# A change to a kernel

A Trainium2 kernel in raw Bass. Each change is traced through the code before it is run; then its result is given, and at the end why.

## The inputs

From the reference program:

~~~python
kernel_name = 'mk_flamingo_gated_d2_seqx_r2_8d3599'
~~~

The reference program's inputs, by name, type and shape:

~~~text
x: float32 [8, 512, 512]
ctx_1024: float32 [8, 77, 512]
g_xattn: float32 [2]
g_ffn: float32 [2]
L0_xattn_Wq: float32 [512, 512]
L0_xattn_bq: float32 [512]
L0_xattn_Wk: float32 [512, 512]
L0_xattn_bk: float32 [512]
L0_xattn_Wv: float32 [512, 512]
L0_xattn_bv: float32 [512]
L0_xattn_Wo: float32 [512, 512]
L0_xattn_bo: float32 [512]
L0_ffn_router_w: float32 [512, 8]
L0_ffn_router_b: float32 [8]
L0_ffn_routed_w1: float32 [8, 512, 256]
L0_ffn_routed_w3: float32 [8, 512, 256]
L0_ffn_routed_w2: float32 [8, 256, 512]
L0_ffn_shared_w1: float32 [2, 512, 256]
L0_ffn_shared_w3: float32 [2, 512, 256]
L0_ffn_shared_w2: float32 [2, 256, 512]
L1_ffn_w1: float32 [2048, 512]
L1_ffn_conv_w: float32 [2048, 1, 3]
L1_ffn_conv_b: float32 [2048]
L1_ffn_w2: float32 [512, 2048]
~~~

## The kernel

This version passes the check below. Parts that the changes do not touch are left out, as marked.

~~~python
from contextlib import ExitStack
import concourse.bass as bass
from concourse import mybir
F32 = mybir.dt.float32
FR = mybir.dt.float32r
BF16 = mybir.dt.bfloat16
I32 = mybir.dt.int32
U32 = mybir.dt.uint32
ALU = mybir.AluOpType
ACT = mybir.ActivationFunctionType
AX = mybir.AxisListType
ds = bass.ds
P = 128
MAGIC = 12582912.0
PASSES = ((0, 0), (0, 1), (1, 0))
# ... lines 16 to 19 left out
def flamingo(nc, x, ctx, ctxT, gates, wqT, wkT, wvT, woT, bq, bk, bv, bo, router_w, router_b,
             w13, w2e, w1T, conv_w, conv_b, w2T, out):
    B, C, D = ctx.shape
    T = x.shape[0]
    S = T // B
    KD = D // P
    NT = T // P
    TB = S // P
    HD = 32
    H = D // HD
    HG = P // HD
    NG = H // HG
    E = router_w.shape[2]
    NE = w13.shape[0]
    NSH = NE - E
    HID = w13.shape[3] // 2
# ... lines 36 to 54 left out
    with ExitStack() as top:
        def keep(name, shape, dt):
            return top.enter_context(nc.sbuf_tensor(name, shape, dt))
# ... lines 58 to 66 left out
        n.B = B
        n.C = C
        n.D = D
# ... lines 70 to 72 left out
        n.HD = HD
        n.HG = HG
# ... lines 75 to 81 left out
        n.NG = NG
        n.NSH = NSH
        n.NT = NT
        n.S = S
# ... lines 86 to 129 left out
        n.w1q = keep("w1q", [P, KD, DH], FR)
# ... lines 131 to 136 left out
def hold(eng, sem, value, passed):
    eng.wait_ge(sem, value)
    eng.sem_inc(passed, 1)
def attention(nc, n):
    B, C, D, S, KD, NT, TB, HD, H, HG, NG, E = n.B, n.C, n.D, n.S, n.KD, n.NT, n.TB, n.HD, n.H, n.HG, n.NG, n.E
# ... lines 142 to 148 stand in the diff
        def sem(name, c=ctx):
            return c.enter_context(nc.semaphore(name))
        wq = sb("wq", [P, 2, KD, D], FR)
# ... lines 152 to 159 stand in the diff
        rb = sb("rb", [P, E], F32)
        half = sb("minus_half", [P, 2], F32)
        eps = sb("eps", [P, 2], F32)
        with ExitStack() as c1:
            wraw = sb("wraw", [P, 4, KD, D], F32, c1)
            wkv = sb("wkv", [P, 2, 2, KD, D], FR, c1)
            craw = sb("craw", [P, KD, B * C], F32, c1)
            cts = sb("cts", [P, 2, KD, B * C], FR, c1)
            bk_s = sb("bk_s", [P, NG], F32, c1)
            bv_s = sb("bv_s", [C, D], F32, c1)
# ... lines 170 to 187 left out
            def _(sp):
# ... lines 189 to 191 left out
                sp.dma_start(bq_s[:], n.bq).then_inc(small_in, 16)
                sp.dma_start(bk_s[:], n.bk).then_inc(small_in, 16)
                sp.dma_start(bv_s[:], n.bv.partition_broadcast(C)).then_inc(small_in, 16)
                sp.dma_start(bo_s[:], n.bo.partition_broadcast(P)).then_inc(small_in, 16)
                sp.dma_start(rb[:], n.router_b.partition_broadcast(P)).then_inc(small_in, 16)
                sp.dma_start(graw[:], n.gates.partition_broadcast(P)).then_inc(small_in, 16)
                sp.dma_start(rw[:], n.router_w).then_inc(small_in, 16)
            @block.gpsimd
# ... lines 200 to 206 stand in the diff
                                   pattern=[[-1, P]], channel_multiplier=1)
            @block.scalar
            def _(act):
                for s, h, (q, v) in zip(srcs, his, loaded):
                    act.wait_ge(q, v)
                    act.activation(h, s, ACT.Copy).then_inc(hi_done, 1)
# ... lines 213 to 215 left out
            def _(dve):
                def lo(i):
                    dve.wait_ge(hi_done, i + 1)
                    dve.wait_ge(loaded[i][0], loaded[i][1])
                    dve.tensor_tensor(los[i], srcs[i], his[i].bitcast(F32), ALU.subtract).then_inc(lo_done, 1)
# ... lines 221 to 223 left out
                use = 0
                for half_b in range(2):
                    for m in range(NG):
                        dve.wait_ge(kv_full, use + 1)
                        bs = slice(half_b * B // 2, (half_b + 1) * B // 2)
                        dve.tensor_scalar(kc[:, bs, m, :],
                                          kv_ps[use % 4][:, 0:B // 2 * C].rearrange("p (b c) -> p b c", c=C),
                                          bk_s[:, m:m + 1], None, ALU.add).then_inc(kv_free, 1)
                        use += 1
                for b in range(B):
                    dve.wait_ge(kv_full, use + 1)
                    dve.tensor_tensor(vc[:, b], kv_ps[use % 4][0:C, :], bv_s[:], ALU.add).then_inc(kv_free, 1)
# ... lines 236 to 241 left out
            def _(pe):
                use = 0
                pe.wait_ge(lo_done, 2)
                N = B // 2 * C
                for half_b in range(2):
                    for m in range(NG):
                        if use >= 4:
                            pe.wait_ge(kv_free, use - 3)
                        for k in range(KD):
                            for pa, pb in PASSES:
                                mm = pe.matmul(kv_ps[use % 4][:, 0:N], wkv[:, 0, pa, k, m * P:(m + 1) * P],
                                               cts[:, pb, k, half_b * N:(half_b + 1) * N],
                                               start=(k == 0 and (pa, pb) == PASSES[0]),
                                               stop=(k == KD - 1 and (pa, pb) == PASSES[-1]))
                        mm.then_inc(kv_full, 1)
                        use += 1
                pe.wait_ge(lo_done, 3)
                for bb in range(B):
                    pe.wait_ge(kv_free, use - 3)
                    for k in range(KD):
                        for pa, pb in PASSES:
                            mm = pe.matmul(kv_ps[use % 4][0:C, :], cts[:, pa, k, bb * C:(bb + 1) * C],
                                           wkv[:, 1, pb, k, :],
                                           start=(k == 0 and (pa, pb) == PASSES[0]),
                                           stop=(k == KD - 1 and (pa, pb) == PASSES[-1]))
                    mm.then_inc(kv_full, 1)
                    use += 1
# ... lines 269 to 275 stand in the diff
        xres = sb("xres", [P, 2, D], F32)
        x1 = sb("x1", [P, 2, D], F32)
        xn2 = sb("xn2", [P, 2, D], F32)
        x2T = sb("x2T", [P, KD, W2], F32)
        st1 = sb("st1", [P, 2, 6], F32)
# ... lines 281 to 287 left out
        mx = sb("mx", [P, 2, H], F32)
        sm = sb("sm", [P, 2, H], F32)
        ri = sb("ri", [P, 2, H], F32)
        s_ps = ctx.enter_context(nc.psum_tensor("s_ps", [P, NG, 512], F32))
        t_ps = ctx.enter_context(nc.psum_tensor("t_ps", [P, 2, 512], F32))
        m_ps = ctx.enter_context(nc.psum_tensor("m_ps", [P, 2, 512], F32))
# ... lines 294 to 303 left out
        t_full = sem("t_full")
        t_hi = sem("t_hi")
        x_free = sem("x_free")
        p_free = sem("p_free")
        n_free = sem("n_free")
        m_full = sem("m_full")
        m_hi = sem("m_hi")
        m_free = sem("m_free")
        s_full = sem("s_full")
        s_sub = sem("s_sub")
        mx_done = sem("mx_done")
        e_done = sem("e_done")
# ... lines 316 to 338 stand in the diff
            return s * (front + first + back) + (front - back)
        def t_base(s):
            return before(s, 2 * NG, 2, 2)
        def m_base(s):
            return before(s, 0, 2, 6)
        def plan(mid, back, front):
            t = (["x0", "x1"] if front else []) + ([("p", 0, g) for g in range(NG)] if mid else []) \
                + (["n0", "n1"] if back else []) + ([("p", 1, g) for g in range(NG)] if mid else [])
# ... lines 347 to 354 stand in the diff
        def _(sp):
            def run(s, b, mid, back, front, par=None):
                par = s % 2 if par is None else par
                if front:
                    if not (isinstance(s, int) and s < 0):
                        sp.wait_ge(xn_done, (s + 1) * 2)
                    sp.dma_start(xin[:], tile_rows2(n.x, s + 1)).then_inc(x_in, 16)
# ... lines 362 to 368 stand in the diff
                        sp.dma_start(n.tile_rows(n.xn2_d, (s - 1) * 2 + j), xn2[:, j]).then_inc(xn2_out, 16)
            def tile_rows2(t, s):
                return n.tile_rows(t, s * 2, 2)
            for q in (ctx_in, small_in, *w_in, hi_done, lo_done, cleared, tanh_done, kv_full, kv_free):
                sp.sem_clear(q)
# ... lines 374 to 377 left out
        def _(pool):
            def rstd(mv_sem, count, mv, ve, rs, out_sem, tmp_count):
                pool.wait_ge(mv_sem, count)
                pool.tensor_tensor(ve[:], mv[:, :, 1], eps[:], ALU.add).then_inc(rs_tmp, 1)
                pool.wait_ge(rs_tmp, tmp_count)
                pool.tensor_tensor(rs[:], ve[:], half[:], ALU.pow).then_inc(out_sem, 1)
            def run(s, b, mid, back, front, par=None):
                par = s % 2 if par is None else par
                tmp = before(s, 0, 1, 1)
                if front:
                    rstd(mv1_done, s * 2 + 4, mv1, ve1, rs1, rs1_done, tmp + 1)
                if back:
                    pool.wait_ge(xres_in, s * 16)
                    for j in range(2):
                        pool.tensor_tensor(xres[:, j], xres[:, j], bo_t[:], ALU.add).then_inc(xb_done, 1)
                if mid:
                    normalise(s, 0)
                if back:
                    rstd(mv2_done, s * 2, mv2, ve2, rs2, rs2_done, tmp + (2 if front else 1))
                if mid:
                    normalise(s, 1)
            def normalise(s, j):
                pool.wait_ge(ri_done, s * 2 + j + 1)
                pool.tensor_tensor(prob[:, j], prob[:, j], ri[:, j].unsqueeze(2).to_broadcast([P, H, C]),
# ... lines 402 to 404 left out
        def _(act):
            def hi(full, count, done, dst, src):
                act.wait_ge(full, count)
                act.activation(dst, src, ACT.Copy).then_inc(done, 1)
            def run(s, b, mid, back, front, par=None):
# ... lines 410 to 420 stand in the diff
                    act.activation(dst, t_ps[0:parts, i % 2].rearrange("p (a b) -> p a b", b=P), ACT.Copy).then_inc(done, 1)
                def exps(j):
                    for pair in range(2):
                        act.wait_ge(s_sub, s * 4 + 2 * j + pair + 1)
                        g = slice(pair * H // 2, (pair + 1) * H // 2)
                        act.activation(prob[:, j, g], prob[:, j, g], ACT.Exp, scale=n.SCALE).then_inc(e_done, 1)
                if mid:
                    exps(0)
                if back:
                    for i, u in enumerate(("o0", "o1")):
# ... lines 431 to 457 stand in the diff
            def run(s, b, mid, back, front, par=None):
# ... lines 459 to 474 stand in the diff
                    dve.tensor_tensor(xT[:, 1, :, part], t_ps[:, t[f"x{j}"] % 2].rearrange("p (a b) -> p a b", b=P),
# ... lines 476 to 496 stand in the diff
                        dve.bn_stats(st[:, j], src_of(j)).then_inc(st_done, 1)
                    for j in range(2):
                        hold(dve, st_done, base + j + 1, n.passed_dve)
                        dve.bn_aggr(mv[:, j], st[:, j]).then_inc(done, 1)
# ... lines 501 to 505 left out
                if front:
                    dve.wait_ge(rs1_done, s + 2)
                    for j in range(2):
                        dve.tensor_scalar(xn[:, j], xin[:, j], mv1[:, j, 0:1], rs1[:, j:j + 1], ALU.subtract,
                                          ALU.mult).then_inc(xn_done, 1)
                if back:
                    for i, u in enumerate(("o0", "o1")):
                        dve.wait_ge(m_hi, hb + i + 1)
                        dve.tensor_tensor(oT[:, 1, 2 * i:2 * i + 2], m_ps[:, m[u] % 2].rearrange("p (a b) -> p a b", b=W2),
                                          oT[:, 0, 2 * i:2 * i + 2].bitcast(F32), ALU.subtract).then_inc(m_free, 1)
# ... lines 516 to 521 left out
                if back:
                    dve.wait_ge(xb_done, s * 2)
                    if not (isinstance(s, int) and s <= 1):
                        dve.wait_ge(x1_out, (s - 1) * 32)
                    for j in range(2):
                        u = f"w{j}"
                        dve.wait_ge(m_full, mb + m[u] + 1)
                        dve.scalar_tensor_tensor(out=x1[:, j], in0=m_ps[:, m[u] % 2], scalar=tg[:, 0:1], in1=xres[:, j],
                                                 op0=ALU.mult, op1=ALU.add).then_inc(m_free, 1)
                    if not mid:
                        x1_stats()
                if mid:
# ... lines 534 to 541 stand in the diff
                        dve.wait_ge(xn2_out, (s - 1) * 32)
# ... lines 543 to 564 stand in the diff
                        dve.tensor_tensor(logits[:, ds((s - 1) * 2 + j, 1), :].rearrange("p o e -> p (o e)"),
                                          m_ps[:, m[u] % 2, 0:E], rb[:], ALU.add).then_inc(m_free, 1)
            whole(dve, run)
        @block.tensor
        def _(pe):
            def run(s, b, mid, back, front, par=None):
                par = s % 2 if par is None else par
                tb, mb = t_base(s), m_base(s)
                t, m = plan(mid, back, front)
                def p_room(j, g):
                    if g >= 2:
                        pe.wait_ge(p_free, s * 2 * NG + j * NG + g - 1)
                    elif j == 0 and front:
                        pe.wait_ge(x_free, s * 2 + g + 3)
                    elif j == 1 and back:
                        pe.wait_ge(n_free, s * 2 + g - 1)
# ... lines 581 to 620 stand in the diff
                if front:
                    pe.wait_ge(xn_done, s * 2 + 4)
                    for j in range(2):
                        if isinstance(s, int) and s == 0:
                            pe.wait_ge(x_free, j + 1)
                        for k in range(KD):
                            mm = pe.transpose(t_ps[:, t[f"x{j}"] % 2, k * P:(k + 1) * P], xn[:, j, k * P:(k + 1) * P],
# ... lines 628 to 634 stand in the diff
                            for pa, pb in PASSES:
                                mm = pe.matmul(m_ps[:, m[f"w{j}"] % 2], oT[:, pa, k, j * P:(j + 1) * P], wo[:, pb, k, :],
                                               start=(k == 0 and (pa, pb) == PASSES[0]),
                                               stop=(k == KD - 1 and (pa, pb) == PASSES[-1]))
                        mm.then_inc(m_full, 1)
                if mid:
                    prob_transposes(0)
                if front:
                    pe.wait_ge(x_free, s * 2 + 4)
                    for i in range(2):
                        m_room(f"q{i}")
                        for g in range(2):
                            mt = 2 * i + g
                            for k in range(KD):
                                for pa, pb in PASSES:
                                    mm = pe.matmul(m_ps[:, m[f"q{i}"] % 2, g * W2:(g + 1) * W2],
                                                   wq[:, pa, k, mt * P:(mt + 1) * P], xT[:, pb, k, :],
                                                   start=(k == 0 and (pa, pb) == PASSES[0]),
                                                   stop=(k == KD - 1 and (pa, pb) == PASSES[-1]))
                        mm.then_inc(m_full, 1)
                if back:
                    pe.wait_ge(xn2_done, s * 2)
                    for j in range(2):
                        if mid:
                            pe.wait_ge(p_free, s * 2 * NG + j + 3)
# ... lines 660 to 662 left out
                        mm.then_inc(t_full, 1)
                    pe.wait_ge(n_free, s * 2)
# ... lines 665 to 673 left out
def experts(nc, n):
    NT, E, KD, D, KH, HID, NSH, NE = n.NT, n.E, n.KD, n.D, n.KH, n.HID, n.NSH, n.NE
# ... lines 676 to 685 left out
    with ExitStack() as ctx:
        def sb(name, shape, dt):
            return ctx.enter_context(nc.sbuf_tensor("e_" + name, shape, dt))
        def sem(name):
            return ctx.enter_context(nc.semaphore("e_" + name))
        def psum(name, shape, dt=F32):
            return ctx.enter_context(nc.psum_tensor("e_" + name, shape, dt))
# ... lines 693 to 699 left out
        before = sb("before", [P, P], BF16)
# ... lines 701 to 727 left out
        hh = sb("hh", [P, NSH, HID], F32)
# ... lines 729 to 735 left out
        s_ps = psum("s_ps", [P, 512])
# ... lines 737 to 815 left out
        def _(pool):
# ... lines 817 to 820 left out
            def split(e):
# ... lines 822 to 825 left out
                pool.tensor_tensor(w[:, ring, 1], wraw[:, par], w[:, ring, 0].bitcast(F32), ALU.subtract).then_inc(w_ready, 1)
# ... lines 827 to 836 left out
            pool.memset(before[:], 1.0).then_inc(masks, 1)
# ... lines 838 to 847 left out
            def stage(t, par, used):
# ... lines 849 to 851 left out
                pool.tensor_copy(scol[:, par], slot[:, :, ds(t, 1)].rearrange("p s o -> p (s o)")).then_inc(scol_done, 1)
# ... lines 853 to 877 left out
        def _(act):
            act.wait_ge(dif_done, 1)
            act.activation(ex[:], dif[:], ACT.Exp).then_inc(ex_done, 1)
            def shared(t, last=False):
# ... lines 882 to 887 left out
                act.activation(hT[:, 0], h_ps[:], ACT.Copy).then_inc(h_hi, 1)
# ... lines 889 to 899 left out
            def routed(r, lead, last):
# ... lines 901 to 908 left out
                act.activation(hT[:, 0, 0:KH], h_ps[:, 0:KH], ACT.Copy).then_inc(h_hi, 1)
            def x_high(g):
                act.wait_ge(x_full, g + 1)
                act.activation(xeT[:, 0], x_ps[:], ACT.Copy).then_inc(x_hi, 1)
            def y_copy(r):
# ... lines 914 to 916 left out
                act.activation(ye[:], y_ps[:], ACT.Copy).then_inc(y_copied, 1)
# ... lines 918 to 941 left out
            for e in range(NSH):
                act.wait_ge(ws_in[e], 32)
                act.activation(w[:, e, 0], wraw[:, e], ACT.Copy).then_inc(ws_hi, 1)
# ... lines 945 to 973 left out
        def _(dve):
            steps = [0]
            def then(ins):
                steps[0] += 1
                ins.then_inc(route, 1)
                dve.wait_ge(route, steps[0])
            for t in range(NT):
                ins = dve.max(top8[:, t], logits[:, t])
            then(ins)
            for t in range(NT):
                ins = dve.max_index(idx8[:, t], top8[:, t], logits[:, t])
            then(ins)
            dve.tensor_tensor(dif[:], top8[:, :, 1], top8[:, :, 0], ALU.subtract).then_inc(dif_done, 1)
            then(dve.tensor_copy(idx[:], idx8[:, :, 0:2].rearrange("p t s -> p s t")))
            dve.wait_ge(consts, 1)
            for s in range(2):
                ins = dve.tensor_tensor(hot[:, s], idx[:, s].unsqueeze(2).to_broadcast([P, NT, E]),
                                        iota_e[:].unsqueeze(1).to_broadcast([P, NT, E]), ALU.is_equal)
            then(ins)
            dve.tensor_tensor(chosen[:], hot[:, 0], hot[:, 1], ALU.add).then_inc(chosen_done, 1)
            dve.wait_ge(counted, 1)
            then(dve.tensor_copy(tot[:], r_ps[:, 1].rearrange("p (t e) -> p e t", e=E)))
            for e in range(E):
                ins = dve.tensor_tensor_scan(cum[:, e], onesf[:], tot[:, e], 0.0, ALU.mult, ALU.add)
# ... lines 998 to 1005 left out
            dve.tensor_tensor(bounds[:], first[:], least[:], ALU.subtract).then_inc(bounds_done, 1)
# ... lines 1007 to 1011 left out
            for s in range(2):
                ins = dve.tensor_tensor(sel[:, s], hot[:, s], pos[:], ALU.mult)
# ... lines 1014 to 1021 left out
            def x_low(g):
                dve.wait_ge(x_hi, g + 1)
                dve.tensor_tensor(xeT[:, 1], x_ps[:], xeT[:, 0].bitcast(F32), ALU.subtract).then_inc(x_lo, 1)
            def shared(t, lead=True, last=False):
                for i in range(NSH):
                    dve.wait_ge(sg_done, t * NSH + i + 1)
                    dve.tensor_tensor(hh[:, i], u_ps[:, i, HID:2 * HID], sg[:, i], ALU.mult).then_inc(hh_done, 1)
# ... lines 1029 to 1033 left out
                dve.tensor_tensor(hT[:, 1], h_ps[:], hT[:, 0].bitcast(F32), ALU.subtract).then_inc(h_lo, 1)
# ... lines 1035 to 1037 left out
            def add_shared(t):
# ... lines 1039 to 1042 left out
                dve.scalar_tensor_tensor(out=x2[:], in0=y_ps[:], scalar=tg[:, 2:3], in1=xr[:], op0=ALU.mult,
                                         op1=ALU.add).then_inc(x2_done, 1)
            def routed(r, last):
                g = r + NT
                dve.wait_ge(sg_done, g + NT * (NSH - 1) + 1)
                dve.tensor_tensor(hh[:, 0], u_ps[:, 0, HID:2 * HID], sg[:, 0], ALU.mult).then_inc(hh_done, 1)
# ... lines 1049 to 1051 left out
                dve.tensor_tensor(hT[:, 1, 0:KH], h_ps[:, 0:KH], hT[:, 0, 0:KH].bitcast(F32),
                                  ALU.subtract).then_inc(h_lo, 1)
            def quantise(c):
# ... lines 1055 to 1057 left out
                dve.tensor_scalar(raw, raw, inv[:, i:i + 1], MAGIC, ALU.mult, ALU.add).then_inc(fq_steps, 1)
# ... lines 1059 to 1063 left out
                dve.tensor_scalar(fq[:, c % 2], raw, MAGIC, None, ALU.subtract).then_inc(fq_steps, 1)
            for e in range(NSH):
                dve.wait_ge(ws_hi, e + 1)
                dve.tensor_tensor(w[:, e, 1], wraw[:, e], w[:, e, 0].bitcast(F32), ALU.subtract).then_inc(ws_ready, 1)
# ... lines 1068 to 1072 left out
            dve.tensor_reduce(inv[:], s_ps[:, 0:2 * NC].rearrange("p (i c) -> p i c", c=NC), AX.X, ALU.add).then_inc(mean_steps, 1)
# ... lines 1074 to 1183 left out
def fuse(nc, n):
    B, C, D, KD, NT, TB = n.B, n.C, n.D, n.KD, n.NT, n.TB
    ident, tg, gate, slot = n.ident, n.tg, n.gate, n.slot
    with ExitStack() as ctx:
        def sb(name, shape, dt=F32):
            return ctx.enter_context(nc.sbuf_tensor(name, shape, dt))
        def sem(name):
            return ctx.enter_context(nc.semaphore(name))
        def psum(name, shape):
            return ctx.enter_context(nc.psum_tensor(name, shape, F32))
# ... lines 1194 to 1220 left out
        sc = sb("sc", [P, TB])
# ... lines 1222 to 1224 left out
        t_ps = psum("f_t_ps", [P, 2, KD, P])
        s_ps = psum("f_s_ps", [P, TB, P])
# ... lines 1227 to 1246 left out
        t_full = sem("f_t_full")
        t_copied = sem("f_t_copied")
        s_full = sem("f_s_full")
# ... lines 1250 to 1262 left out
        q_done = sem("q_done")
# ... lines 1264 to 1266 left out
        def steps(eng, run, straight=3):
# ... lines 1268 to 1285 left out
        def _(sp):
            def load(b, par):
                sp.dma_start(x2[:, par], n.tile_rows(n.x2_d, b * TB, TB)).then_inc(x2_in[par], 16)
            def load_ctx(b, par):
                sp.dma_start(craw[:, par], n.ctx[ds(b, 1)].rearrange("o c d -> c (o d)")).then_inc(ctx_in[par], 16)
                sp.dma_start(ctraw[:, par], n.ctxT[:, :, ds(b * C, C)]).then_inc(ctx_in[par], 16)
            def run(s, back, mid, front, par):
                if mid:
                    if loads(s):
                        sp.wait_ge(comb, (s + 1) * 2 * TB)
                        load(s + 2, par)
                    sp.wait_ge(x3_done, (s + 1) * TB)
                    sp.dma_start(n.tile_rows(n.x3_d, s * TB, TB), x3[:]).then_inc(x3_out, 16)
                    if loads(s):
                        load_ctx(s + 2, par)
                if back:
                    sp.wait_ge(xd_done, s * TB)
                    sp.dma_start(n.tile_rows(n.xd_d, (s - 1) * TB, TB), xd[:]).then_inc(xd_out, 16)
# ... lines 1304 to 1312 left out
        def _(pool):
            def gather(b, par):
                pool.tensor_copy(ycol[:, par], slot[:, :, ds(b * TB, TB)]).then_inc(ycol_done, 1)
# ... lines 1316 to 1321 left out
            def rstd(which, mv_sem, count, out_sem, ve_count):
                pool.wait_ge(mv_sem, count)
                pool.tensor_tensor(ve[:, which], mv[:, which, :, 1], eps[:], ALU.add).then_inc(ve_done, 1)
                pool.wait_ge(ve_done, ve_count)
                pool.tensor_tensor(rs[:, which], ve[:, which], half[:], ALU.pow).then_inc(out_sem, 1)
            def run(s, back, mid, front, par):
                if loads(s):
                    hold(pool, comb, (s + 1) * 2 * TB, n.passed_pool)
                    gather(s + 2, par)
                if isinstance(s, int) and s == 0:
                    pool.dma_start(n.w1q[:].rearrange("p k f -> p (k f)"), n.w1q_d[:, :]).then_inc(fw_in, 16)
                    pool.dma_start(n.w2q[:].rearrange("p k f -> p (k f)"), n.w2q_d[:, :]).then_inc(fw_in, 16)
                if front:
                    if mid:
                        pool.wait_ge(xn_done, (s + 1) * TB)
                    rstd(0, mv1_done, (s + 2) * TB, rs1_done, s * 2 + 2 if mid else 1)
                if mid:
                    rstd(1, mv2_done, (s + 1) * TB, rs2_done, s * 2 + (3 if front else 2))
# ... lines 1340 to 1349 left out
        def _(act):
            def run(s, back, mid, front, par):
                if mid:
                    for j in range(TB):
                        act.wait_ge(t_full, s * TB + j + 1)
                        act.activation(xT[:, j], t_ps[:, j % 2], ACT.Copy).then_inc(t_copied, 1)
                if back:
                    act.wait_ge(nmr2_done, s)
                    if not (isinstance(s, int) and s == 1):
                        act.wait_ge(xd_done, (s - 1) * TB)
                    for j in range(TB):
                        act.activation(xq[:, j], x3[:, j], ACT.Identity, bias=nmr[:, 1, j:j + 1],
                                       scale=rs[:, 1, j:j + 1]).then_inc(x4_done, 1)
                if mid:
                    act.wait_ge(nm_done, s + 1)
                    for j in range(TB):
                        act.activation(pr[:, j], s_ps[:, j, 0:C], ACT.Exp, bias=nm[:, j:j + 1],
                                       accum_out=su[:, j:j + 1]).then_inc(e_done, 1)
                    act.wait_ge(p_full, s + 1)
                    act.activation(prT[:], p_ps[0:C], ACT.Copy).then_inc(p_copied, 1)
                if back:
                    act.wait_ge(sc_done, s)
                    for j in range(TB):
                        act.activation(xq[:, j], xq[:, j], ACT.Copy, bias=MAGIC, scale=sc[:, j:j + 1]).then_inc(q_done, 1)
                if front:
                    act.wait_ge(nmr1_done, s + 2)
                    for j in range(TB):
                        act.activation(xn[:, j], x1[:, 1 - par, j], ACT.Identity, bias=nmr[:, 0, j:j + 1],
                                       scale=rs[:, 0, j:j + 1]).then_inc(xn_done, 1)
            whole(act, run)
        @block.vector
        def _(dve):
# ... lines 1382 to 1389 left out
            def dequantise(s, j):
                if j == 0 and not (isinstance(s, int) and s == 1):
                    dve.wait_ge(xd_out, (s - 1) * 16)
                dve.wait_ge(q_done, (s - 1) * TB + j + 1)
                dve.tensor_scalar(xd[:, j], xq[:, j], MAGIC, dq[:, j:j + 1], ALU.subtract, ALU.mult).then_inc(xd_done, 1)
            def combine_first(o):
                for j in range(TB):
                    dve.scalar_tensor_tensor(out=y1[:, o, j], in0=y1[:, o, j], scalar=gcol[:, o, 0, j:j + 1],
                                             in1=x2[:, o, j], op0=ALU.mult, op1=ALU.add).then_inc(comb, 1)
            def combine_second(s, o):
                for j in range(TB):
                    dve.wait_ge(comb, (s + 1) * 2 * TB + j + 1)
                    dve.scalar_tensor_tensor(out=x1[:, o, j], in0=y2[:, o, j], scalar=gcol[:, o, 1, j:j + 1],
                                             in1=y1[:, o, j], op0=ALU.mult, op1=ALU.add).then_inc(comb, 1)
            def run(s, back, mid, front, par):
                o = 1 - par
                if front:
                    dve.tensor_copy(gcol[:, o], gate[:, :, ds((s + 1) * TB, TB)]).then_inc(gcol_done, 1)
# ... lines 1408 to 1417 left out
                if back:
# ... lines 1419 to 1427 left out
                    dve.tensor_scalar(sc[:], ami[:], 127.0, None, ALU.mult).then_inc(sc_done, 1)
# ... lines 1429 to 1461 left out
            def run(s, back, mid, front, par):
                if not mid:
                    return
                for j in range(TB):
                    pe.wait_ge(xn_done, s * TB + j + 1)
                    if not (isinstance(s, int) and s * TB + j < 2):
                        pe.wait_ge(t_copied, s * TB + j - 1)
                    for k in range(KD):
                        mm = pe.transpose(t_ps[:, j % 2, k], xn[:, j, k * P:(k + 1) * P], ident[:])
                    mm.then_inc(t_full, 1)
                pe.wait_ge(ctx_in[par], half_of(s - 1) * 32 + 32)
                for j in range(TB):
                    pe.wait_ge(t_copied, s * TB + j + 1)
                    for k in range(KD):
                        mm = pe.matmul(s_ps[:, j, 0:C], xT[:, j, k], ctraw[:, par, k], start=(k == 0), stop=(k == KD - 1))
                mm.then_inc(s_full, 1)
                pe.wait_ge(e_done, s * TB + TB)
                for j in range(TB):
                    mm = pe.transpose(p_ps[0:C, j], pr[:, j], ident[:])
                mm.then_inc(p_full, 1)
                pe.wait_ge(p_copied, s + 1)
                for j in range(TB):
                    if not (isinstance(s, int) and s * TB + j < 2):
                        pe.wait_ge(x3_done, s * TB + j - 1)
                    pe.matmul(o_ps[:, j % 2], prT[:, j], craw[:, par], start=True, stop=True).then_inc(o_full, 1)
            whole(pe, run)
def ffn(nc, n):
    B, S, D, KD, NT, TB, DH, KF = n.B, n.S, n.D, n.KD, n.NT, n.TB, n.DH, n.KF
    ident, w1q, w2q, cw, cb, g2 = n.ident, n.w1q, n.w2q, n.cw, n.cb, n.g2
    RING = 4
    with ExitStack() as ctx:
        def sb(name, shape, dt=F32, c=ctx):
            return c.enter_context(nc.sbuf_tensor("b_" + name, shape, dt))
        def sem(name, c=ctx):
            return c.enter_context(nc.semaphore("b_" + name))
# ... lines 1497 to 1502 left out
        mx = sb("mx", [P, TB])
# ... lines 1504 to 1510 left out
        t_ps = ctx.enter_context(nc.psum_tensor("b_t_ps", [P, 512], F32))
# ... lines 1512 to 1515 left out
        t_full = sem("t_full")
# ... lines 1517 to 1558 left out
            def run(s, f1, quant, f2, front, par):
                if front:
                    if not (isinstance(s, int) and s < 0):
                        sp.wait_ge(t_full, (s + 1) * TB)
                    sp.dma_start(xd[:], n.tile_rows(n.xd_d, (s + 1) * TB, TB)).then_inc(xd_in, 16)
                if quant:
                    if not (isinstance(s, int) and s < 3):
                        sp.wait_ge(out_done, (s - 2) * 16)
                    sp.dma_start(x3[:, 1 - par], n.tile_rows(n.x3_d, (s - 1) * TB, TB)).then_inc(x3_in[1 - par], 16)
                if f2:
                    sp.wait_ge(o_done, (s - 1) * TB)
                    sp.dma_start(n.tile_rows(n.out, (s - 2) * TB, TB), x3[:, par]).then_inc(out_done, 16)
# ... lines 1571 to 1574 left out
            def run(s, f1, quant, f2, front, par):
                if not quant:
                    return
                for m in range(0, KF, 1 if f1 else 2):
                    if m == 0:
                        pool.wait_ge(row_done, s)
                    pool.tensor_tensor(h[:, 1 - par, m], h[:, 1 - par, m], srow[:], ALU.mult).then_inc(u_done, 1)
# ... lines 1582 to 1584 left out
            def run(s, f1, quant, f2, front, par):
                def silu(m):
                    act.wait_ge(conv_done, s * KF + m + 1)
                    if not (isinstance(s, int) and s < 2):
                        act.wait_ge(hq_done, (s - 2) * KF + m + 1)
                    act.activation(h[:, par, m], av[:, m % RING], ACT.Silu).then_inc(h_done, 1)
                for m in range(KF):
                    if f1:
                        act.wait_ge(f_full, s * KF + m + 1)
                        if m >= RING or not (isinstance(s, int) and s == 0):
                            act.wait_ge(h_done, s * KF + m + 1 - RING)
                        act.activation(av[:, m % RING], f_ps[:, m % RING], ACT.Identity, bias=cb[:, m:m + 1],
                                       scale=cw[:, m, 1:2]).then_inc(mid_tap, 1)
                        if m >= 1:
                            silu(m - 1)
                    if quant and m == 5:
                        act.wait_ge(row_full, s)
                        if not (isinstance(s, int) and s == 1):
                            act.wait_ge(u_done, (s - 1) * KF)
                        act.activation(srow[:], q_ps[:], ACT.Copy).then_inc(row_done, 1)
                if f1:
                    silu(KF - 1)
                if front:
                    for j in range(TB):
                        act.wait_ge(t_full, (s + 1) * TB + j + 1)
                        act.activation(xdT[:, 0, :, j], transposed(j), ACT.Copy).then_inc(t_hi, 1)
# ... lines 1611 to 1730 left out
def kernel(x, ctx_1024, g_xattn, g_ffn, L0_xattn_Wq, L0_xattn_bq, L0_xattn_Wk, L0_xattn_bk, L0_xattn_Wv,
# ... lines 1732 to 1737 left out
    def rows(w):
# ... lines 1739 to 1743 left out
    B, S, D = x.shape
# ... lines 1745 to 1747 left out
    w1 = np.asarray(L1_ffn_w1)
    ins = {
# ... lines 1750 to 1780 left out
~~~

## The check

Each version is built for the chip and then run in the instruction-level simulator with its race detector on. The run must end, and the outputs must be finite and agree with the reference within bounds. A version can fail by a data race, a semaphore race, a deadlock, NaN or inf, wrong values, a read of memory that it has not written, or a refusal by the build. The simulator fills memory that was never written with NaN and refuses most reads of bytes that still belong to an earlier tile.

## Change 1, to the kernel above

~~~diff
--- before.py
+++ after.py
@@ -142,7 +142,6 @@
     ident, tg, logits = n.ident, n.tg, n.logits
     W2 = 2 * P
     NSTEP = n.T // W2
-    GC = HG * C
     with ExitStack() as ctx:
         def sb(name, shape, dt, c=ctx):
             return c.enter_context(nc.sbuf_tensor(name, shape, dt))
@@ -152,8 +151,6 @@
         wo = sb("wo", [P, 2, KD, D], FR)
         kc = sb("k_all", [P, B, NG, C], F32)
         vc = sb("v_all", [C, B, D], F32)
-        kbd = sb("k_blocks", [P, 2, NG, GC], FR)
-        vb = sb("v_batch", [C, D], F32)
         bq_s = sb("bq_s", [P, NG], F32)
         bo_t = sb("bo_t", [P, D], F32)
         rw = sb("rw", [P, KD, E], F32)
@@ -200,7 +197,6 @@
             def _(pool):
                 pool.memset(half[:], -0.5)
                 pool.memset(eps[:], EPS_LN)
-                pool.memset(kbd[:].bitcast(F32), 0.0)
                 pool.memset(ident[:], 0.0).then_inc(cleared, 1)
                 pool.wait_ge(cleared, 1)
                 pool.affine_select(out=ident[:], in_=ident[:], compare_op=ALU.not_equal, fill=1.0, base=0,
@@ -269,7 +265,7 @@
         xin = sb("xin", [P, 2, D], F32)
         xn = sb("xn", [P, 2, D], F32)
         xT = sb("xT", [P, 2, KD, W2], FR)
-        qT = sb("qT", [P, 2, 2, NG, W2], FR)
+        qT = sb("qT", [P, 2, NG, W2], F32)
         prob = sb("prob", [P, 2, H, C], F32)
         pT = sb("pT", [C, H, W2], F32)
         oT = sb("oT", [P, 2, NG, W2], FR)
@@ -316,23 +312,13 @@
         sum_done = sem("sum_done")
         ri_done = sem("ri_done")
         p_done = sem("p_done")
-        bd_hi = sem("bd_hi")
-        k_bd = sem("k_bd")
-        v_done = sem("v_done")
+        q_done = sem("q_done")
         xn2_done = sem("xn2_done")
         x1_out = sem("x1_out")
         xn2_out = sem("xn2_out")
         def whole(eng, run):
-            run(-1, -1, False, False, True)
-            run(0, 0, True, False, True)
-            run(1, 0, True, True, True)
-            if B > 2:
-                with eng.Fori(1, B - 1) as b:
-                    run(b * 2, b, True, True, True, 0)
-                    run(b * 2 + 1, b, True, True, True, 1)
-            run(NSTEP - 2, B - 1, True, True, True)
-            run(NSTEP - 1, B - 1, True, True, False)
-            run(NSTEP, B, False, True, False)
+            for s in range(-1, NSTEP + 1):
+                run(s, s // 2, 0 <= s < NSTEP, s >= 1, s < NSTEP - 1)
         def before(s, first, front, back):
             if isinstance(s, int):
                 return max(0, min(s + 1, NSTEP)) * front + max(0, s) * first + max(0, s - 1) * back
@@ -347,8 +333,19 @@
             m = (["o0", "o1", "w0", "w1"] if back else []) + (["q0", "q1"] if front else []) \
                 + (["r0", "r1"] if back else [])
             return {u: i for i, u in enumerate(t)}, {u: i for i, u in enumerate(m)}
-        def kc_heads(q, b):
-            return kc[q, ds(b, 1), :, :].rearrange("p o g c -> p (o g) c")
+        def room(s, u, mid, back, front):
+            d, q, i = before(s, 0, 0, 6), before(s, 0, 2, 0), int(u[1])
+            if u[0] == "o":
+                if isinstance(s, int) and s == 1:
+                    return q_done, q - 1 + i
+                return m_free, d - 1 + i
+            if u[0] == "w":
+                return m_free, d + 1 + i
+            if u[0] == "q":
+                if back:
+                    return m_free, d + 3 + i
+                return (q_done, q - 1 + i) if s >= 0 else None
+            return (q_done, q + 1 + i) if front else (m_free, d + 3 + i)
         assert NG == 4 and B >= 2
         block = ctx.enter_context(nc.Block())
         @block.sync
@@ -362,7 +359,7 @@
                 if back:
                     sp.dma_start(xres[:], tile_rows2(n.x, s - 1)).then_inc(xres_in, 16)
                     for j in range(2):
-                        sp.wait_ge(m_free, m_base(s) + plan(mid, back, front)[1][f"w{j}"] + 1)
+                        sp.wait_ge(m_free, before(s, 0, 0, 6) + 3 + j)
                         sp.dma_start(n.tile_rows(n.x1_d, (s - 1) * 2 + j), x1[:, j]).then_inc(x1_out, 16)
                     for j in range(2):
                         sp.wait_ge(xn2_done, (s - 1) * 2 + j + 1)
@@ -410,11 +407,6 @@
                 par = s % 2 if par is None else par
                 tb, mb = t_base(s), m_base(s)
                 t, m = plan(mid, back, front)
-                def keys(b):
-                    for i in range(HG):
-                        q = slice(i * HD, (i + 1) * HD)
-                        act.activation(kbd[q, 0, :, i * C:(i + 1) * C], kc_heads(q, b),
-                                       ACT.Copy).then_inc(bd_hi, 1)
                 def tcopy(u, dst, done, parts=P):
                     i = t[u]
                     act.wait_ge(t_full, tb + i + 1)
@@ -431,27 +423,24 @@
                         act.wait_ge(m_full, mb + m[u] + 1)
                         act.activation(oT[:, 0, 2 * i:2 * i + 2], m_ps[:, m[u] % 2].rearrange("p (a b) -> p a b", b=W2),
                                        ACT.Copy).then_inc(m_hi, 1)
-                if mid and par == 0:
-                    act.activation(vb[:], vc[:, ds(b, 1), :].rearrange("c o d -> c (o d)"), ACT.Copy).then_inc(v_done, 1)
                 if front:
                     for j in range(2):
                         tcopy(f"x{j}", xT[:, 0, :, j * P:(j + 1) * P], t_hi)
                 if mid:
                     exps(1)
-                    for g in range(NG):
-                        tcopy(("p", 0, g), pT[:, g * HG:(g + 1) * HG, 0:P], p_free, C)
-                if par == 1 and front:
-                    keys(b + 1)
+                    for i in range(HG):
+                        tcopy(("p", 0, i), pT[:, i * NG:(i + 1) * NG, 0:P], p_free, C)
                 if front:
                     for i in range(2):
                         u = f"q{i}"
                         act.wait_ge(m_full, mb + m[u] + 1)
                         for g in range(2):
-                            act.activation(qT[:, 1 - par, 0, 2 * i + g], m_ps[:, m[u] % 2, g * W2:(g + 1) * W2],
-                                           ACT.Identity, bias=bq_s[:, 2 * i + g:2 * i + g + 1]).then_inc(m_hi, 1)
+                            ins = act.activation(qT[:, 1 - par, 2 * i + g], m_ps[:, m[u] % 2, g * W2:(g + 1) * W2],
+                                                 ACT.Identity, bias=bq_s[:, 2 * i + g:2 * i + g + 1])
+                        ins.then_inc(q_done, 1)
                 if mid:
-                    for g in range(NG):
-                        tcopy(("p", 1, g), pT[:, g * HG:(g + 1) * HG, P:W2], p_free, C)
+                    for i in range(HG):
+                        tcopy(("p", 1, i), pT[:, i * NG:(i + 1) * NG, P:W2], p_free, C)
             whole(act, run)
         @block.vector
         def _(dve):
@@ -459,16 +448,9 @@
                 par = s % 2 if par is None else par
                 tb, mb = t_base(s), m_base(s)
                 t, m = plan(mid, back, front)
-                hb = before(s, 0, 4, 2)
+                hb = before(s, 0, 0, 2)
+                db = before(s, 0, 0, 6)
                 sb0 = before(s, 0, 2, 2)
-                def keys(b):
-                    for i in range(HG):
-                        q = slice(i * HD, (i + 1) * HD)
-                        dve.wait_ge(bd_hi, b * HG + i + 1)
-                        hi = kbd[q, 0, :, i * C:(i + 1) * C].bitcast(F32)
-                        dve.tensor_tensor(kbd[q, 1, :, i * C:(i + 1) * C],
-                                          kc_heads(q, b), hi,
-                                          ALU.subtract).then_inc(k_bd, 1)
                 def xlow(j):
                     part = slice(j * P, (j + 1) * P)
                     dve.wait_ge(t_hi, s * 2 + j + 3)
@@ -476,21 +458,21 @@
                                       xT[:, 0, :, part].bitcast(F32), ALU.subtract).then_inc(x_free, 1)
                 def softmax_in(j):
                     for pair in range(2):
-                        dve.wait_ge(s_full, s * 4 + 2 * j + pair + 1)
+                        dve.wait_ge(s_full, s * 2 + j + 1)
                         hs = slice(pair * H // 2, (pair + 1) * H // 2)
-                        sc = s_ps[:, 2 * pair:2 * pair + 2, 0:GC].rearrange("p g (i c) -> p g i c", c=C)
-                        mxp = mx[:, j, hs].rearrange("p (g i) -> p g i", i=HG)
+                        sc = s_ps[:, 2 * pair:2 * pair + 2, 0:NG * C].rearrange("p i (g c) -> p i g c", c=C)
+                        mxp = mx[:, j, hs].rearrange("p (i g) -> p i g", g=NG)
                         dve.tensor_reduce(mxp, sc, AX.X, ALU.max).then_inc(mx_done, 1)
                         dve.wait_ge(mx_done, s * 4 + 2 * j + pair + 1)
-                        dve.tensor_tensor(prob[:, j, hs].rearrange("p (g i) c -> p g i c", i=HG), sc,
-                                          mxp.unsqueeze(3).to_broadcast([P, 2, HG, C]), ALU.subtract).then_inc(s_sub, 1)
+                        dve.tensor_tensor(prob[:, j, hs].rearrange("p (i g) c -> p i g c", g=NG), sc,
+                                          mxp.unsqueeze(3).to_broadcast([P, 2, NG, C]), ALU.subtract).then_inc(s_sub, 1)
                 def softmax_sum(j):
                     dve.wait_ge(e_done, s * 4 + 2 * j + 2)
                     dve.tensor_reduce(sm[:, j], prob[:, j], AX.X, ALU.add).then_inc(sum_done, 1)
                     dve.wait_ge(sum_done, s * 2 + j + 1)
                     dve.reciprocal(ri[:, j], sm[:, j]).then_inc(ri_done, 1)
                 def x1_stats():
-                    dve.wait_ge(m_free, mb + m["w1"] + 1)
+                    dve.wait_ge(m_free, db + 4)
                     norm_stats(lambda j: x1[:, j], st2, mv2, mv2_done, sb0 + (2 if front else 0))
                 def norm_stats(src_of, st, mv, done, base):
                     for j in range(2):
@@ -534,8 +516,6 @@
                     if back:
                         x1_stats()
                     softmax_sum(1)
-                if par == 1 and front:
-                    keys(b + 1)
                 if back:
                     dve.wait_ge(rs2_done, s)
                     if not (isinstance(s, int) and s <= 1):
@@ -543,22 +523,11 @@
                     for j in range(2):
                         dve.tensor_scalar(xn2[:, j], x1[:, j], mv2[:, j, 0:1], rs2[:, j:j + 1], ALU.subtract,
                                           ALU.mult).then_inc(xn2_done, 1)
-                for i in range(2):
-                    if front:
-                        u = f"q{i}"
-                        for g in range(2):
-                            dve.wait_ge(m_hi, hb + (2 if back else 0) + 2 * i + 2)
-                            ins = dve.scalar_tensor_tensor(
-                                out=qT[:, 1 - par, 1, 2 * i + g], in0=m_ps[:, m[u] % 2, g * W2:(g + 1) * W2],
-                                scalar=bq_s[:, 2 * i + g:2 * i + g + 1], in1=qT[:, 1 - par, 0, 2 * i + g].bitcast(F32),
-                                op0=ALU.add, op1=ALU.subtract)
-                        ins.then_inc(m_free, 1)
-                    if back and i == 0:
-                        for j in range(2):
-                            dve.wait_ge(t_full, tb + t[f"n{j}"] + 1)
-                            dve.tensor_copy(x2T[:, :, j * P:(j + 1) * P],
-                                            t_ps[:, t[f"n{j}"] % 2].rearrange("p (a b) -> p a b", b=P)).then_inc(n_free, 1)
                 if back:
+                    for j in range(2):
+                        dve.wait_ge(t_full, tb + t[f"n{j}"] + 1)
+                        dve.tensor_copy(x2T[:, :, j * P:(j + 1) * P],
+                                        t_ps[:, t[f"n{j}"] % 2].rearrange("p (a b) -> p a b", b=P)).then_inc(n_free, 1)
                     for j in range(2):
                         u = f"r{j}"
                         dve.wait_ge(m_full, mb + m[u] + 1)
@@ -581,40 +550,39 @@
                     elif j == 1:
                         pe.wait_ge(p_free, s * 2 * NG + g + 3)
                 def m_room(u):
-                    if not (isinstance(s, int) and mb + m[u] < 2):
-                        pe.wait_ge(m_free, mb + m[u] - 1)
+                    need = room(s, u, mid, back, front)
+                    if need is not None:
+                        pe.wait_ge(*need)
                 def scores(j):
+                    use = s * 2 + j
+                    if use:
+                        pe.wait_ge(s_sub, use * 2)
                     for g in range(NG):
-                        if g % 2 == 0 and not (isinstance(s, int) and s * 4 + 2 * j + g // 2 < 2):
-                            pe.wait_ge(s_sub, s * 4 + 2 * j + g // 2 - 1)
-                        for pa, pb in PASSES:
-                            mm = pe.matmul(s_ps[:, g, 0:GC], qT[:, par, pa, g, j * P:(j + 1) * P], kbd[:, pb, g, :],
-                                           start=((pa, pb) == PASSES[0]), stop=((pa, pb) == PASSES[-1]))
-                        if g % 2:
-                            mm.then_inc(s_full, 1)
+                        for i in range(HG):
+                            rows = slice(i * HD, (i + 1) * HD)
+                            mm = pe.matmul(s_ps[:, i, g * C:(g + 1) * C], qT[rows, par, g, j * P:(j + 1) * P],
+                                           kc[rows, b, g, :], start=True, stop=True)
+                    mm.then_inc(s_full, 1)
                 def prob_transposes(j):
                     pe.wait_ge(p_done, s * 2 + j + 1)
                     for g in range(NG):
                         p_room(j, g)
                         for i in range(HG):
-                            mm = pe.transpose(t_ps[0:C, t[("p", j, g)] % 2, i * P:(i + 1) * P], prob[:, j, g * HG + i, :],
+                            mm = pe.transpose(t_ps[0:C, t[("p", j, g)] % 2, i * P:(i + 1) * P], prob[:, j, g * NG + i, :],
                                               ident[:])
                         mm.then_inc(t_full, 1)
                 if mid:
-                    if par == 0:
-                        pe.wait_ge(k_bd, b * HG + HG)
-                    pe.wait_ge(m_free, mb)
+                    pe.wait_ge(q_done, before(s, 0, 2, 0))
                     scores(0)
                 if back:
                     pe.wait_ge(p_free, s * 2 * NG)
-                    pe.wait_ge(v_done, b if par == 0 else b + 1)
                     for i in range(2):
                         m_room(f"o{i}")
                         for g in range(2):
                             for h in range(HG):
                                 hh = (2 * i + g) * HG + h
                                 mm = pe.matmul(m_ps[h * HD:(h + 1) * HD, m[f"o{i}"] % 2, g * W2:(g + 1) * W2],
-                                               vb[:, hh * HD:(hh + 1) * HD], pT[:, hh, :], start=True, stop=True)
+                                               vc[:, (s - 1) // 2, hh * HD:(hh + 1) * HD], pT[:, h * NG + 2 * i + g, :], start=True, stop=True)
                         mm.then_inc(m_full, 1)
                 if mid:
                     scores(1)
@@ -628,7 +596,7 @@
                                               ident[:])
                         mm.then_inc(t_full, 1)
                 if back:
-                    pe.wait_ge(m_free, mb + m["o1"] + 1)
+                    pe.wait_ge(m_free, before(s, 0, 0, 6) + 2)
                     for j in range(2):
                         m_room(f"w{j}")
                         for k in range(KD):
~~~

### Trace

1. Hunks in order.
   - `GC`, `kbd`, `vb` and the memset of `kbd` go.
   - `qT` becomes `[P, 2, NG, W2]` F32.
   - Semaphores `bd_hi`, `k_bd`, `v_done` go; `q_done` comes.
   - `whole` is unrolled from -1 to NSTEP.
   - `kc_heads` gives way to `room`.
   - SP's wait for x1 uses a new `m_free` count.
   - ACT loses `keys` and the `vb` copy. Its q copies raise `q_done`, and its `pT` slices become `i * NG`.
   - DVE loses `keys` and the q low parts. `hb`, `db`, the softmax layout and `x1_stats` change.
   - PE gets a new `m_room`, row-tiled `scores`, a new head index in the transposes and in the o matmuls, and a new wait before w.

2. Unrolling. The old sequence was -1, 0, 1, pairs up to 2B-3, NSTEP-2, NSTEP-1, NSTEP. The old b for s=0 was 0, for s=1 was 0, for s=2 was 1: `s // 2`. The flags agree: mid for 0..NSTEP-1, back for 1..NSTEP, front up to NSTEP-2. For an integer 1 ≤ s < NSTEP, `before` gives (s+1)·front + s·first + (s-1)·back, the same as the symbolic form. Guards such as `s <= 1` do not fire at s=2, so the waits remain. Unrolling alone alters no count.

3. Producers of `m_free`. Per back step DVE now raises it for o0, o1, w0, w1, r0, r1: six. `db = before(s, 0, 0, 6)` is 0 at s=1, 6 at s=2, 6(NSTEP-1) at s=NSTEP. `x1_stats` waits db+4, after w1. SP waits db+3+j, exactly w_j. PE before w waits db+2, both low halves of `oT`. All match, with no q left in the total.

4. `m_hi` now counts only the two o copies of a back step. `hb = before(s, 0, 0, 2)` is 0 at s=1 and 2 at s=2, and DVE waits `hb + i + 1`. The q copies no longer touch it, so the counts agree. `m_full` still rises for o, w, q and r; `m_base` with (2, 6) stays right.

5. Does `room` protect each `m_ps` bank? Every plan list has even pairs, so unit digit i always lands in bank i.
   - s=-1: q has None; the banks are unused.
   - s=0: q waits q_done 2-1+i = 1, 2: the copies of step -1.
   - s=1: o waits q_done 4-1+i = 3, 4: the copies of step 0. w waits m_free 1, 2; q waits 3, 4; r waits q_done 4+1+i = 5, 6.
   - s=2: d=6, o waits m_free 5, 6, which are r0 and r1 of step 1.
   - s=NSTEP-1: no front, so r waits d+3+i, the w release.
   - s=NSTEP: o waits d-1+i, again the preceding r.

   Each wait names the last reader of that bank. The readers are ACT for q and DVE for the rest, so no two engines meet on one bank.

6. `q_done` is raised on the second activation of each pair. Does that cover the first? The Trainium skill describes ScalarE's queue as strict FIFO, and the increment belongs to the later engine instruction. At s=0 the scores wait `before(0, 0, 2, 0)` = 2, both halves from step -1. At s=NSTEP-1 the wait is 2·NSTEP, and fronts run -1..NSTEP-2, that is NSTEP steps of two. The value is reachable.

7. `qT` reuse. ACT at step s writes half `1 - par`, which scores of step s-1 read. ACT first waits `m_full` of q at step s, raised by a matmul issued after those scores. The TensorE page states that matmuls start and complete in program order, so the overwrite follows the reads. At s=-1, par is 1 and half 0 is written; step 0 reads half 0.

8. Row tiling. `s_ps[:, i, g * C:(g + 1) * C]` takes `qT[rows, ...]` and `kc[rows, b, g, :]`, both at partitions 32i, K=32, both F32, a legal pairing at 0/32/64/96. The PSUM page says that different row tiles may not write the same bank at once. Here row tile i writes bank i only, because one `[P, NG, 512]` F32 row is 2 KiB. Within a bank the four g matmuls write disjoint columns, each a complete sum with `start=True`, so clearing the bits loses nothing.

9. Bank release for `scores`. Use 0 skips the wait; use 1 waits `s_sub` 2; use 2 waits 4. DVE raises two per j after its subtract, and the reduce was already waited through `mx_done`. `s_full` is now one per j, and softmax waits `s * 2 + j + 1`. Scores of j depend only on the softmax of the earlier j, as the old g=2 wait did, so no new cycle is formed.

10. Head order. Real head hh = G·4+h has its scores in bank h, column block G. Softmax reads "p i (g c)" into flat index h·NG+G. Transpose unit g takes `prob[:, j, g * NG + i]`, and ACT stores it in `pT[:, i * NG:(i + 1) * NG]`, preserving the flat index. The o matmul reads `h * NG + 2 * i + g` with `vc` columns hh·32. For G=1, h=2: column block 6·32 and pT index 9 = bank 2, block 1. Consistent; NG is asserted 4, and HG is 128/32 = 4.

11. Removed waits. `k_bd` and `v_done` guarded copies that no longer exist. `kc` and `vc` are written by DVE in the earlier block, and the old ACT `keys` and `vb` copies read them in the second block with no semaphore either. The boundary is in omitted lines, but the `kv_free` and `kv_full` clears by SP in the new block also rest on it. `(s - 1) // 2` at s=1,2 gives 0, at s=3 gives 1, at NSTEP gives B-1: in range. The old wait for all of `m_free` before scores also covered r of step s-1; o's `room` waits now cover that bank, and `t_ps` reuse still has `p_free, s * 2 * NG`.

12. Progress. The q copies on ACT wait only for PE's q. PE's q needs w released by DVE, which sits before softmax_sum(1) in DVE's code. r needs q_done, raised by ACT before its p1 copies. No loop appears on the printed lines.

13. Names and space. `qT` shrinks from 16 to 8 KiB and `kbd` and `vb` vanish. The semaphore name `q_done` also occurs in `fuse`, whose context opens after attention's has closed. The Trainium skill does not say whether a name may recur; this stays a small residual risk.

14. Forecast: every count, bank and head index checked agrees. The riskiest new access is the row-tiled write of `s_ps`, closed by bank index `i` matching the row tile, and by `pe.wait_ge(s_sub, use * 2)`. The version is expected to pass.

Verdict before the run: it passes the check (chance of passing: 82 in 100).

### Result

The version passed the check. It also gave the right result on a Trainium2 chip.

## Why change 1 passed

A near version failed with a data race:

~~~text
PsumBankConflict: PSUM bank conflict (core 0): DVE READ(s_ps) and the earlier PE WRITE(s_ps) both use PSUM bank 0, partitions 0-31, and nothing orders them: the earlier instruction is PE instruction #261 and engine DVE is only synchronized with PE instructions through #256.
Prior Instruction I-2616 :  PE Matmult out=[dt.float32@s_ps_set+231:[[2048, 128], [1, 77]]] in=[dt.float32@k_all_set+231:[[2464, 32], [1, 77]], dt.float32@qT_set+768:[[2048, 32], [1, 128]]] start_tensor_calc=True stop_tensor_calc=True tile_size=(32, 128) tile_position=(0, 0) 
[cut]
~~~

From that version to this one (the hunks that bear on the fault; 4 others are left out):

~~~diff
--- before.py
+++ after.py
@@ -459,12 +459,12 @@
                 def softmax_in(j):
                     for pair in range(2):
-                        dve.wait_ge(s_full, s * 4 + 2 * j + pair + 1)
+                        dve.wait_ge(s_full, s * 2 + j + 1)
                         hs = slice(pair * H // 2, (pair + 1) * H // 2)
-                        sc = s_ps[:, :, 2 * pair * C:(2 * pair + 2) * C].rearrange("p i (g c) -> p g i c", c=C)
-                        mxp = mx[:, j, hs].rearrange("p (g i) -> p g i", i=HG)
+                        sc = s_ps[:, 2 * pair:2 * pair + 2, 0:NG * C].rearrange("p i (g c) -> p i g c", c=C)
+                        mxp = mx[:, j, hs].rearrange("p (i g) -> p i g", g=NG)
                         dve.tensor_reduce(mxp, sc, AX.X, ALU.max).then_inc(mx_done, 1)
                         dve.wait_ge(mx_done, s * 4 + 2 * j + pair + 1)
-                        dve.tensor_tensor(prob[:, j, hs].rearrange("p (g i) c -> p g i c", i=HG), sc,
-                                          mxp.unsqueeze(3).to_broadcast([P, 2, HG, C]), ALU.subtract).then_inc(s_sub, 1)
+                        dve.tensor_tensor(prob[:, j, hs].rearrange("p (i g) c -> p i g c", g=NG), sc,
+                                          mxp.unsqueeze(3).to_broadcast([P, 2, NG, C]), ALU.subtract).then_inc(s_sub, 1)
                 def softmax_sum(j):
                     dve.wait_ge(e_done, s * 4 + 2 * j + 2)
@@ -555,13 +555,13 @@
                         pe.wait_ge(*need)
                 def scores(j):
+                    use = s * 2 + j
+                    if use:
+                        pe.wait_ge(s_sub, use * 2)
                     for g in range(NG):
-                        if g % 2 == 0 and not (isinstance(s, int) and s * 4 + 2 * j + g // 2 < 2):
-                            pe.wait_ge(s_sub, s * 4 + 2 * j + g // 2 - 1)
                         for i in range(HG):
                             rows = slice(i * HD, (i + 1) * HD)
                             mm = pe.matmul(s_ps[:, i, g * C:(g + 1) * C], qT[rows, par, g, j * P:(j + 1) * P],
                                            kc[rows, b, g, :], start=True, stop=True)
-                        if g % 2:
-                            mm.then_inc(s_full, 1)
+                    mm.then_inc(s_full, 1)
                 def prob_transposes(j):
                     pe.wait_ge(p_done, s * 2 + j + 1)
~~~

`scores` gives each row group its own bank: `s_ps[:, i, g * C:(g + 1) * C]` puts row tile i in bank i. That meets the PSUM page's rule that different row tiles may not write one bank at once. The price is that every g writes all four banks, so none is finished until g=3. The same page forbids two engines on one bank and 32-partition quadrant at once, even in disjoint columns.

`mm.then_inc(s_full, 1)` after both loops and `dve.wait_ge(s_full, s * 2 + j + 1)` keep DVE out until the last matmul. `pe.wait_ge(s_sub, use * 2)` keeps PE out until both subtracts of the earlier j.

The near version raised `s_full` at g=1 and g=3, and its pair 0 read columns of g=0 and g=1 across all banks. The message shows PE writing `s_ps_set+231` with 77 columns: 231 = 3·77, so g=3 in bank 0. DVE, synchronized through #256, read bank 0 unordered with #261. Columns were disjoint, the bank was not.

Before the change `s_ps[:, g, 0:GC]` kept each g in its own bank, so raising `s_full` after two g released two finished banks.

The trace in hindsight. The forecast was right. Steps 8 and 9 decided it: bank i per row tile, one `s_full` per j, and the `s_sub` waits of 2 and 4. Step 9 checked both directions by count but did not spell out that every bank stays open until g=3, which is what the near version broke.

Step 8 is false where it says "one `[P, NG, 512]` F32 row is 2 KiB": a partition's row is 2048 F32, 8 KiB, as the message's step of 2048 shows; one 512-element slice is 2 KiB. The bank conclusion stands.

Step 5 is wrong that the readers are "ACT for q and DVE for the rest": ACT also reads the o units from `m_ps`, into `oT[:, 0, 2 * i:2 * i + 2]`. DVE's `dve.wait_ge(m_hi, hb + i + 1)` puts that read before its own, so DVE is still the last reader and the waits in `room` hold.

Step 13's doubt over the repeated name `q_done` is settled by the pass. Step 11 rested on left-out lines for the block boundary; the checked run found no race there.

To carry over. When matmuls are split into row tiles so that each tile owns a PSUM bank and a loop revisits every bank, check that the reader's semaphore rises only after the last visit, and that the next pass waits for every read of those banks; disjoint columns do not help.
